# A change to a kernel

A Trainium2 kernel in raw Bass. Each change is traced through the code before it is run; then its result is given, and at the end why.

## The inputs

The reference program's inputs, by name, type and shape:

~~~text
L0_attn_hidden_states: float32 [8, 512, 256]
L0_attn_w_kv_d: float32 [256, 32]
L0_attn_w_q_d: float32 [256, 32]
L0_attn_w_k_u: float32 [32, 128]
L0_attn_w_q_u: float32 [32, 128]
L0_attn_w_v_u: float32 [32, 256]
L0_attn_w_rope_k: float32 [256, 128]
L0_attn_w_rope_q: float32 [32, 128]
L0_attn_w_o: float32 [256, 256]
L0_ffn_Wa: float32 [256, 768]
L0_ffn_Wp: float32 [256, 256]
L0_ffn_w_std: float32 [16]
L0_ffn_w_rec: float32 [16]
L1_attn_Wq: float32 [256, 2048]
L1_attn_Wk: float32 [256, 2048]
L1_attn_Wv: float32 [256, 2048]
L1_attn_Wo: float32 [2048, 256]
L1_attn_betas: float32 [1, 16, 1, 128]
L1_ffn_ln_gamma: float32 [256]
L1_ffn_ln_beta: float32 [256]
L1_ffn_spline_bases: float32 [64, 4, 16]
L1_ffn_spline_slopes: float32 [64, 4, 16]
L1_ffn_output_scale: float32 [64]
~~~

## The kernel

This version passes the check below. Parts that the changes do not touch are left out, as marked.

~~~python
import math
from contextlib import ExitStack
import numpy as np
import concourse.bass as bass
from concourse import mybir
F32 = mybir.dt.float32
BF16 = mybir.dt.bfloat16
ALU = mybir.AluOpType
ACT = mybir.ActivationFunctionType
AXX = mybir.AxisListType.X
P = 128
B, S, HID = 8, 512, 256
NBLK = S // P
KC = HID // P
H, HD = 16, 16
# ... lines 16 to 19 left out
GH = 4
NG = H // GH
NPART = 3
Q_SLOT = (0, 1, 2, 0, 1, 0)
K_SLOT = (0, 0, 0, 1, 1, 2)
STACK = len(Q_SLOT) * HD
# ... lines 26 to 28 left out
BIG = 1.0e30
# ... lines 30 to 35 left out
def shape_constants(phase):
    cols = {}
    parts = []
    def put(name, a):
        at = sum(x.shape[1] for x in parts)
        parts.append(a.astype(np.float32))
        cols[name] = (at, at + a.shape[1])
    r = np.arange(P)
    put("ident", np.eye(P))
    if phase == 1:
        seg = r // SEG
        ok = (seg[:, None] == seg[None, :]) & (r[None, :] <= r[:, None])
        put("mask_seg", np.where(ok, 0.0, -BIG))
# ... lines 49 to 66 left out
    put("mask_qk", np.where(r[None, :] > r[:, None], -BIG, 0.0))
    put("mask_kq", np.where(r[None, :] < r[:, None], -BIG, 0.0))
    one = np.zeros((P, GH))
    for h in range(GH):
        one[STACK + h * NPART:STACK + (h + 1) * NPART, h] = 1.0
# ... lines 72 to 79 left out
    def sb(self, name, shape, dt=F32):
        return self.ctx.enter_context(self.nc.sbuf_tensor(name, shape, dt))
# ... lines 82 to 105 left out
def spread(ap, shape):
    return ap.broadcast_to(shape)
def load_layer0(nc, sc, w, cst, col, A):
    with ExitStack() as ctx:
# ... lines 110 to 124 left out
        def _(sp):
            for dst, src in (
                (cst[:, :], A["consts0"]),
# ... lines 128 to 137 left out
                (hs[:, 0, :], A["w_std"].unsqueeze(0).broadcast_to([P, H])),
                (hs[:, 1, :], A["w_rec"].unsqueeze(0).broadcast_to([P, H])),
# ... lines 140 to 149 left out
        def _(dve):
# ... lines 151 to 156 left out
            link(nc.vector.tensor_copy(w["ident_b"][:, :], cst[:, slice(*col["ident"])]))
            nc.vector.tensor_copy(w["mask_qk"][:, :], cst[:, slice(*col["mask_qk"])])
            nc.vector.tensor_copy(w["mask_kq"][:, :], cst[:, slice(*col["mask_kq"])])
# ... lines 160 to 179 left out
            link(nc.vector.tensor_scalar(hs[:, 5, :], hs[:, 4, :], -1.0, 1.0, ALU.mult, ALU.add))
            link(nc.vector.tensor_tensor(hs[:, 4, :], hs[:, 4, :], hs[:, 3, :], ALU.mult))
            link(nc.vector.tensor_tensor(hs[:, 5, :], hs[:, 5, :], hs[:, 3, :], ALU.mult))
            std, swap, keep = (spread(hs[:, n, :].unsqueeze(2), [P, H, HH]) for n in (2, 4, 5))
            for k in range(KC):
                q_std, k_std, q_low, k_low = (heads(wa[:, k, at:at + P]) for at in (0, P, 2 * P + HID, 3 * P + HID))
                q_out, k_out = heads(w["q_f"][:, k, :]), heads(w["k_f"][:, k, :])
                link(nc.vector.tensor_tensor(q_out[:, :, 0:HH], q_std, std, ALU.mult))
                link(nc.vector.tensor_tensor(k_out[:, :, 0:HH], k_std, std, ALU.mult))
                for out, swapped, kept in ((q_out, k_low, q_low), (k_out, q_low, k_low)):
                    link(nc.vector.tensor_tensor(out[:, :, HH:HD], swapped, swap, ALU.mult))
                    link(nc.vector.tensor_tensor(hs2[:, :, :], kept, keep, ALU.mult))
                    link(nc.vector.tensor_tensor(out[:, :, HH:HD], out[:, :, HH:HD], hs2[:, :, :], ALU.add))
def project_layer0(nc, ps, seen, w, cst, col, A, parts_dram, v_dram):
    with ExitStack() as ctx:
# ... lines 195 to 251 left out
        def _(pool):
# ... lines 253 to 256 left out
            def inv_std(turn, p):
                wait_apart(pool, var_ready, upto(turn, p, 1, 1), seen)
                nc.gpsimd.tensor_scalar(rstd[:, :], mv[:, :, 1], EPS, None, ALU.add).then_inc(eps_added, 1)
                wait_apart(pool, eps_added, upto(turn, p, 1, 1), seen)
                nc.gpsimd.tensor_tensor(rstd[:, :], rstd[:, :], power[:, :], ALU.pow).then_inc(rstd_ready, 1)
            def batch(turn, p, last):
                if not last:
                    inv_std(turn, p + 1)
                for n, tensor in enumerate(ORDER):
                    if tensor < 2:
                        wait_apart(pool, rope_terms, upto(turn, p, 2, tensor + 1), seen)
                        nc.gpsimd.tensor_tensor(full[tensor][:, :, :], rc[:, :, :], rs[:, :, :], ALU.add).then_inc(rope_full, 1)
                    wait_apart(pool, hi_ready, upto(turn, p, 4, n + 1), seen)
                    nc.gpsimd.tensor_tensor(rest[tensor][:, :, :], full[tensor][:, :, :], part[tensor][:, 0, :, :], ALU.subtract).then_inc(rest_ready, 1)
                    wait_apart(pool, mid_ready, upto(turn, p, 4, n + 1), seen)
                    nc.gpsimd.tensor_tensor(part[tensor][:, 2, :, :], rest[tensor][:, :, :], part[tensor][:, 1, :, :], ALU.subtract).then_inc(lo_ready, 1)
# ... lines 273 to 322 left out
        def _(dve):
            def normalise(turn, p):
# ... lines 325 to 334 left out
                for k in range(NBLK):
                    last = nc.vector.tensor_scalar(xn[:, k, :], x[:, k, :], mv[:, k, 0:1], rstd[:, k:k + 1], ALU.subtract, ALU.mult)
                last.then_inc(xn_ready, 1)
            def batch(turn, p, last):
# ... lines 339 to 341 left out
                for n in range(2):
                    at = 4 * n
# ... lines 344 to 346 left out
                    for f in range(NHALF):
                        nc.vector.tensor_tensor(rc[:, f, :], ps[:, at + f, :], cst[:, slice(*col["rope_c"])], ALU.mult)
                        done = nc.vector.tensor_tensor(rs[:, f, :], ps[:, at + 2 + f, :], cst[:, slice(*col["rope_s"])], ALU.mult)
                    done.then_inc(rope_terms, 1)
            by_pairs(dve, normalise, batch)
        @block.tensor
        def _(pe):
            ident = cst[:, slice(*col["ident"])]
            def product(out, pairs):
                for n, (lhsT, rhs) in enumerate(pairs):
                    last = nc.tensor.matmul(out, lhsT, rhs, start=(n == 0), stop=(n == len(pairs) - 1))
                return last
            def turn_x(turn, p):
                pe.wait_ge(xn_ready, upto(turn, p, 1, 1))
                for c in range(KC):
                    for k in range(NBLK):
                        last = nc.tensor.transpose(ps[:, 4 + c, k * P:(k + 1) * P], xn[:, k, c * P:(c + 1) * P], ident)
                last.then_inc(xt_psum, 1)
            def latent(turn, p):
                pe.wait_ge(xt_ready, upto(turn, p, 1, 1))
                product(ps[0:2 * LAT, 6, :], [(w["d"][:, c, :], xT[p % PAR][:, c, :]) for c in range(KC)]).then_inc(d_psum, 1)
            def values(turn, p, kind):
                for k in range(NBLK):
                    blk = slice(k * P, (k + 1) * P)
                    if kind == ATTN:
                        pairs = [(dT[p][LAT:2 * LAT, blk], w["v_a"][LAT:2 * LAT, :])]
                    else:
                        pairs = [(xT[p][:, c, blk], w["v_f"][:, c, :]) for c in range(KC)]
                    last = product(ps[:, 2 * kind + k // 2, (k % 2) * HID:(k % 2 + 1) * HID], pairs)
                    if k % 2:
                        last.then_inc(v_psum, 1)
            def start(turn, p):
                turn_x(turn, p)
                latent(turn, p)
            def batch(turn, p, last):
                for n, name in enumerate(("q_f", "k_f")):
                    if n:
                        pe.wait_ge(d_ready, upto(turn, p, 1, 1))
                    for f in range(NHALF):
                        done = product(ps[:, 4 + 2 * n + f, :],
                                       [(w[name][:, c, f * P:(f + 1) * P], xT[p][:, c, :]) for c in range(KC)])
                    done.then_inc(ffn_psum, 1)
                if not (early(turn) and p == 0):
                    pe.wait_ge(v_ready, upto(turn, p, 4, 0))
                for f in range(NHALF):
                    cols = slice(f * P, (f + 1) * P)
                    product(ps[:, f, :], [(w["q_a"][:, cols], dT[p][0:LAT, :])])
                    done = product(ps[:, 2 + f, :], [(w["q_b"][:, cols], dT[p][0:LAT, :])])
                done.then_inc(rope_psum, 1)
                pe.wait_ge(ffn_full, upto(turn, p, 2, 2))
                for f in range(NHALF):
                    cols = slice(f * P, (f + 1) * P)
                    rope = [(w["kr_a"][:, c, cols], xT[p][:, c, :]) for c in range(KC)]
                    product(ps[:, 4 + f, :], [(w["k_a"][LAT:2 * LAT, cols], dT[p][LAT:2 * LAT, :])] + rope)
                    done = product(ps[:, 6 + f, :], [(w["kr_b"][:, c, cols], xT[p][:, c, :]) for c in range(KC)])
                done.then_inc(rope_psum, 1)
                pe.wait_ge(rope_terms, upto(turn, p, 2, 1))
                values(turn, p, ATTN)
                if not last:
                    pe.wait_ge(rope_terms, upto(turn, p, 2, 2))
                    turn_x(turn, p + 1)
                values(turn, p, FFN)
                if not last:
                    latent(turn, p + 1)
            by_pairs(pe, start, batch)
def attend_layer0(nc, ps, w, cst, col, parts_dram, v_dram, o_dram):
    NSLOT = 8
    NOUT = 4
    NU = B * NG * 2
    START = [sum(S - j * P for j in range(k)) for k in range(NBLK + 1)]
    QUAD = P // GH
    S_CHUNKS = ((0, 0, 4), (1, 0, 2), (1, 2, 2), (2, 0, 1), (2, 1, 1), (2, 2, 1), (2, 3, 1), (3, 0, 1), (3, 1, 1), (3, 2, 1), (3, 3, 1))
    N_S = len(S_CHUNKS)
    E_CHUNKS = ((0, 0, 2), (0, 2, 2), (1, 0, 2), (1, 2, 2), (2, 0, 4), (3, 0, 4))
    N_E = len(E_CHUNKS)
    S_AT = ((0, 1), (2, 3), (4, 5), (6, 7), (8, 9), (10,))
    MAX_AT, PV_AT = 1, 2
    N_LOAD = 7
    with ExitStack() as ctx:
        t = Scope(nc, ctx)
        qs = [t.sb(f"a_q{n}", [P, GH, S], BF16) for n in range(NSLOT)]
        ks = [t.sb(f"a_k{n}", [P, GH, S], BF16) for n in range(NSLOT)]
# ... lines 429 to 435 stand in the diff
        s_ready, s_taken = t.sem("score_ready"), t.sem("score_taken")
        mt_ready, m_placed = (t.sem("max_" + n) for n in ("turned", "placed"))
        st_ready, exp_done = t.sem("turned_score_ready"), t.sem("prob_ready")
# ... lines 439 to 445 stand in the diff
        @block.sync
        def _(sp):
            def load(u):
                at, slot = u // 2, u % NSLOT
                q, k = parts_dram[2 * (u % 2)], parts_dram[2 * (u % 2) + 1]
                heads = slice(at * GH, (at + 1) * GH)
                row = 0
                for m in (NPART, NPART - 1, NPART - 2):
                    sp.dma_start(qs[slot][row:row + m * HD, :, :],
                                 q[0:m, :, heads, :].rearrange("a d h n -> (a d) h n")).then_inc(loaded[slot], 16)
                    one = NPART - m
                    sp.dma_start(ks[slot][row:row + m * HD, :, :].rearrange("p h n -> p (h n)"),
                                 k[one:one + 1, :, heads, :].rearrange("a d h n -> a d (h n)").broadcast_to([m, HD, GH * S])).then_inc(loaded[slot], 16)
                    row += m * HD
                sp.dma_start(vs[slot][:, :, :, :].rearrange("p k h c -> p (k h c)"), v_dram[u % 2][at, :, :]).then_inc(loaded[slot], 16)
            for u in range(NSLOT):
                load(u)
            for u in range(NU - NSLOT):
                sp.wait_ge(pv_ready, u + 1)
                load(u + NSLOT)
        @block.gpsimd
        def _(pool):
            def store(u):
                pool.wait_ge(o_taken, u + 1)
                for h in range(GH):
                    pool.dma_start(o_dram[u % 2][u // 2 * GH + h, :, :],
                                   ot[u % NOUT][h * QUAD:h * QUAD + HD + 1, :]).then_inc(o_stored[u % NOUT], 16)
            for u in range(NU):
                store(u)
            for n in range(NOUT):
                pool.wait_ge(o_stored[n], NU // NOUT * GH * 16)
        @block.tensor
        def _(pe):
            pe.wait_ge(m_step, PRESET)
            def score(u, c):
                slot, (k, h0, n), at = u % NSLOT, S_CHUNKS[c], u * N_S + c
                if c == 0:
                    pe.wait_ge(loaded[slot], (u // NSLOT + 1) * (16 * N_LOAD))
                if at >= 2:
# ... lines 485 to 495 stand in the diff
                    last = nc.tensor.transpose(mt(k * P, (k + 1) * P), mp[:, k * GH:(k + 1) * GH, :].rearrange("p h m -> p (h m)"),
                                               w["ident_b"][:, :])
                last.then_inc(mt_ready, 1)
            def turned_score(u, c):
                slot, (k, h0, n), at = u % NSLOT, E_CHUNKS[c], u * N_E + c
                if c == 0:
                    pe.wait_ge(m_placed, u + 1)
                if at >= 2:
                    pe.wait_ge(exp_done, at - 1)
                wide = S - k * P
                each = S // wide
                for lo in range(0, n, each):
                    bank, heads = 2 * (at % 2) + lo // each, min(each, n)
                    for h in range(heads):
                        nc.tensor.matmul(ps[:, bank, h * wide:(h + 1) * wide], ks[slot][0:STACK + MROWS, h0 + lo + h, k * P:(k + 1) * P],
                                         qs[slot][0:STACK + MROWS, h0 + lo + h, k * P:S], start=(h == 0), stop=False, skip_group_check=True)
                    diagonal = ps[:, bank, 0:heads * wide].rearrange("p (h c) -> p h c", h=heads)[:, :, 0:P]
                    last = nc.tensor.matmul(diagonal, w["ident_b"][:, :], w["mask_kq"][:, :].unsqueeze(1).broadcast_to([P, heads, P]),
                                            start=False, stop=True, skip_group_check=True)
                last.then_inc(st_ready, 1)
            def values(u, k):
                slot = u % NSLOT
                if k == 0:
                    pe.wait_ge(exp_done, N_E * (u + 1))
                    if u:
                        pe.wait_ge(o_taken, u)
                for h in range(GH):
                    last = nc.tensor.matmul(ps[h * QUAD:h * QUAD + HD + 1, 6, k * P:S], vs[slot][:, k, h, :],
                                            pt[u % 2][:, h, START[k]:START[k + 1]], start=(k == 0), stop=(k == NBLK - 1),
                                            skip_group_check=True)
                if k == NBLK - 1:
                    last.then_inc(pv_ready, 1)
            for u in range(2):
                for c in range(N_S):
                    score(u, c)
                if u == 0:
                    turn_max(0)
            for u in range(NU):
                for c in range(N_E):
                    turned_score(u, c)
                    if c == MAX_AT and u + 1 < NU:
                        turn_max(u + 1)
                    if u and c >= PV_AT:
                        values(u - 1, c - PV_AT)
                    if u + 2 < NU:
                        for i in S_AT[c]:
                            score(u + 2, i)
            for k in range(NBLK):
                values(NU - 1, k)
        @block.scalar
        def _(act):
            def copy_max(u):
                act.wait_ge(mt_ready, u + 1)
                nc.scalar.activation(qs[u % NSLOT][STACK:STACK + MROWS, :, :], mt(0, S).unsqueeze(1).broadcast_to([MROWS, GH, S]),
                                     ACT.Copy).then_inc(m_placed, 1)
            def take_out(u):
                if u >= NOUT:
                    act.wait_ge(o_stored[u % NOUT], GH * 16 * (u // NOUT))
                act.wait_ge(pv_ready, u + 1)
                nc.scalar.activation(ot[u % NOUT][:, :], ps[:, 6, :], ACT.Copy).then_inc(o_taken, 1)
            copy_max(0)
            for u in range(NU):
                for c, (k, h0, n) in enumerate(E_CHUNKS):
                    at = u * N_E + c
                    act.wait_ge(st_ready, at + 1)
                    if c == 0 and u >= 2:
                        act.wait_ge(pv_ready, u - 1)
                    wide = S - k * P
                    banks = n * wide // S if wide <= S // 2 else n
                    src = ps[:, 2 * (at % 2):2 * (at % 2) + banks, :]
                    src = src.rearrange("p b (h c) -> p (b h) c", c=wide) if wide <= S // 2 else src[:, :, 0:wide]
                    nc.scalar.activation(pt[u % 2][:, h0:h0 + n, START[k]:START[k + 1]], src, ACT.Exp, scale=float(HD) ** -0.5).then_inc(exp_done, 1)
                    if c == 1 and u >= 2:
                        take_out(u - 2)
                    if c == MAX_AT + 1 and u + 1 < NU:
                        copy_max(u + 1)
            take_out(NU - 2)
            take_out(NU - 1)
# ... lines 574 to 579 stand in the diff
                    cst[STACK:STACK + MROWS, slice(*col["own_max"])].unsqueeze(2).broadcast_to([MROWS, GH, S]))
            last.then_inc(m_step, 1)
            for u in range(NU):
# ... lines 583 to 594 stand in the diff
                nc.vector.tensor_tensor(mp[:, :, 2], mrest[:, :], mp[:, :, 1], ALU.subtract).then_inc(m_step, 1)
def tokens(ap, b):
    return ap[bass.ds(b, 1), :, :].rearrange("a (k p) c -> p (a k) c", p=P)
def gate_layer0(nc, ps, seen, w, cst, col, A, o_dram, inv_dram, x1_dram):
    N_LOAD = 4 * KC
    with ExitStack() as ctx:
        t = Scope(nc, ctx)
        x, x1 = ([t.sb(f"g_{n}{p}", [P, NBLK, HID]) for p in range(PAR)] for n in ("x", "x1"))
        oT, sums = ([[t.sb(f"g_{n}{p}{kind}", [P, KC, S]) for kind in range(2)] for p in range(PAR)] for n in ("oT", "sum"))
        all_sums = t.sb("g_all_sums", [P, 2, S])
        e = [t.sb(f"g_e{p}", [P, 2 * S]) for p in range(PAR)]
        g = [t.sb(f"g_g{p}", [P, 2 * S]) for p in range(PAR)]
        sums_in, inverted, inverse_out = (t.sem("g_" + n) for n in ("sums_in", "inverted", "inverse_out"))
        loaded, x_in, x1_out = ([t.sem(f"g_{n}{p}") for p in range(PAR)] for n in ("loaded", "x_in", "x1_out"))
        scaled, projected, gated, x1_ready = (t.sem("g_" + n) for n in ("scaled", "projected", "gated", "x1_ready"))
        sig_ready, by_gate = t.sem("g_sig_ready"), t.sem("g_by_gate")
        block = ctx.enter_context(nc.Block())
        @block.sync
        def _(sp):
            def load_x(turn, p):
                sp.dma_start(x[p % PAR][:, :, :], tokens(A["x"], turn * PAR + p)).then_inc(x_in[p % PAR], 16)
            def load(turn, p):
                b, q = turn * PAR + p, p % PAR
                for kind in (ATTN, FFN):
                    for c in range(KC):
                        heads = o_dram[kind][bass.ds(b * H + c * (P // HD), P // HD), :, :]
                        sp.dma_start(oT[q][kind][:, c, :], heads[:, 0:HD, :]).then_inc(loaded[q], 16)
                        sp.dma_start(sums[q][kind][:, c, :],
                                     inv_dram[kind][bass.ds(b * H + c * (P // HD), P // HD), :]
                                     .unsqueeze(1).broadcast_to([P // HD, HD, S])).then_inc(loaded[q], 16)
            def store(turn, p):
                sp.wait_ge(x1_ready, upto(turn, p, 1, 1))
                sp.dma_start(tokens(x1_dram, turn * PAR + p), x1[p][:, :, :]).then_inc(x1_out[p], 16)
            for kind in (ATTN, FFN):
                sp.dma_start(all_sums[:, kind, :], o_dram[kind][:, HD:HD + 1, :].rearrange("h a n -> h (a n)")).then_inc(sums_in, 16)
            for kind in (ATTN, FFN):
                sp.wait_ge(inverted, kind + 1)
                sp.dma_start(inv_dram[kind], all_sums[:, kind, :]).then_inc(inverse_out, 16)
            sp.wait_ge(inverse_out, 32)
            for p in range(PAR):
                load(0, p)
                load_x(0, p)
            with sp.Fori(0, B // PAR - 1) as turn:
                for p in range(PAR):
                    sp.wait_ge(projected, upto(turn, p, 2, 2))
                    load(turn, p + PAR)
                    store(turn, p)
                    load_x(turn, p + PAR)
            for p in range(PAR):
                store(B // PAR - 1, p)
                sp.wait_ge(x1_out[p], B // PAR * 16)
        @block.gpsimd
        def _(pool):
            def scale(turn, p):
                wait_apart(pool, loaded[p % PAR], (turn + p // PAR) * (16 * N_LOAD) + 16 * N_LOAD, seen)
                for kind in (ATTN, FFN):
                    nc.gpsimd.tensor_tensor(oT[p % PAR][kind][:, :, :], oT[p % PAR][kind][:, :, :],
                                            sums[p % PAR][kind][:, :, :], ALU.mult).then_inc(scaled, 1)
            def batch(turn, p, last):
                if not last:
                    scale(turn, p + 1)
                if not early(turn):
                    wait_apart(pool, x1_out[p], turn * 16, seen)
                wait_apart(pool, x_in[p], turn * 16 + 16, seen)
                wait_apart(pool, gated, upto(turn, p, 1, 1), seen)
                nc.gpsimd.tensor_tensor(x1[p][:, :, :].rearrange("p k c -> p (k c)"), x[p][:, :, :].rearrange("p k c -> p (k c)"),
                                        g[p][:, :], ALU.add).then_inc(x1_ready, 1)
            by_pairs(pool, scale, batch)
        @block.tensor
        def _(pe):
            def batch(turn, p, last):
                for kind in (ATTN, FFN):
                    pe.wait_ge(scaled, upto(turn, p, 2, kind + 1))
                    if kind == 0 and not early(turn):
                        pe.wait_ge(x1_ready, upto(turn, p, 1, 1 - PAR))
                    wo = w["o_a"] if kind == ATTN else w["o_f"]
                    for k in range(NBLK):
                        for c in range(KC):
                            last_mm = nc.tensor.matmul(ps[:, 4 * p + 2 * kind + k // 2, (k % 2) * HID:(k % 2 + 1) * HID],
                                                       oT[p][kind][:, c, k * P:(k + 1) * P], wo[:, c, :], start=(c == 0), stop=(c == KC - 1))
# ... lines 675 to 685 left out
        def _(dve):
# ... lines 687 to 689 left out
            def batch(turn, p, last):
                s_ps, y_ps = (ps[:, at:at + 2, :].rearrange("p k n -> p (k n)") for at in (4 * p, 4 * p + 2))
# ... lines 692 to 694 left out
                nc.vector.tensor_tensor(g[p][:, :], y_ps, e[p][:, :], ALU.mult).then_inc(by_gate, 1)
                dve.wait_ge(by_gate, upto(turn, p, 1, 1))
                nc.vector.tensor_tensor(g[p][:, :], s_ps, g[p][:, :], ALU.mult).then_inc(gated, 1)
            by_pairs(dve, None, batch)
def recur_layer1(nc, ps, seen, col, A, x1_dram, s1_dram):
    NGRP = 4
    NPAIR = NSEG // 2
    WB = DK + 1
    with ExitStack() as ctx:
        t = Scope(nc, ctx)
        cst = t.sb("cst1", [P, A["consts1"].shape[1]])
# ... lines 706 to 710 left out
        ident_b = t.sb("m_ident_b", [P, P], BF16)
# ... lines 712 to 726 left out
        at = [t.sb(f"m_at{g}", [P, GH, S]) for g in range(NGRP)]
        pr = t.sb("m_pr", [P, NPAIR, P])
        prT = t.sb("m_prT", [P, S])
        negm, psum_, prec = t.sb("m_negm", [P, NPAIR]), t.sb("m_psum", [P, NPAIR]), t.sb("m_prec", [P, NPAIR])
# ... lines 731 to 768 left out
        def khalf(s):
            return slice(SEG * (s % 2), SEG * (s % 2) + SEG)
        def qhalf(s):
            return khalf(s + 1)
        def region(lo, hi, part=slice(0, P)):
# ... lines 774 to 785 left out
        def _(sp):
            sp.dma_start(xs[:, :, :], tokens(x1_dram, 0)).then_inc(x_in, 16)
            sp.dma_start(cst[:, :], A["consts1"]).then_inc(w_in, 16)
            with nc.allow_non_contiguous_dma(reason="2048 words, once"):
                sp.dma_start(share[:, 0, :], A["betas"].rearrange("a h b p -> p (a h b)")).then_inc(w_in, 16)
            for g in range(NGRP):
                cols = slice(g * GH * DK, (g + 1) * GH * DK)
# ... lines 793 to 810 left out
        def _(pool):
            nc.gpsimd.memset(power[:, :], -0.5).then_inc(power_set, 1)
            pool.wait_ge(power_set, 1)
            def inv_std(b):
                wait_apart(pool, var_ready, b + 1, seen)
                nc.gpsimd.tensor_scalar(rstd[:, :], mv[:, :, 1], EPS, None, ALU.add).then_inc(eps_added, 1)
# ... lines 817 to 821 left out
            def normalise(m, h):
                pool.wait_ge(rs_ready, m.upto(GH, h + 1))
                p = pr
                nc.gpsimd.tensor_tensor(p[:, :, :], p[:, :, :], prec[:, :].unsqueeze(2).broadcast_to([P, NPAIR, P]), ALU.mult).then_inc(pn_ready, 1)
# ... lines 826 to 837 left out
        def _(pe):
            ident = cst[:, slice(*col["ident"])]
# ... lines 840 to 851 left out
            def project(m, h, bank, c):
                if h == 0 and bank == 2 and c == 0:
                    pe.wait_ge(w_in, group_in(m.g))
                    pe.wait_ge(xt_ready, m.b + 1)
                if c == 0 and not (m.first and h == 0):
                    pe.wait_ge(qk_ready, m.upto(2 * GH, 2 * h + bank - 3))
                weights = wq if bank == 2 else wk
                last = nc.tensor.matmul(ps[:, bank, :], weights[:, c, m.head(h) * DK:(m.head(h) + 1) * DK], xT[:, c, :],
# ... lines 860 to 862 left out
            def project_v(m, k, bank):
                product(ps[:, bank, :], [(xT[:, c, k * P:(k + 1) * P], wv[:, c, m.g * GH * DK:(m.g + 1) * GH * DK])
                                         for c in range(KC)]).then_inc(v_psum, 1)
            PROJECT_FIRST = ((2, 0), (2, 1), (3, 0))
            def turn_keys(m, h):
# ... lines 868 to 871 left out
                for p in range(NPAIR):
                    blk = slice(p * P, (p + 1) * P)
                    last = nc.tensor.transpose(ps[:, 5, blk], sk[:, blk], ident)
                last.then_inc(kn_psum, 1)
            def score(m, h):
# ... lines 877 to 879 left out
                nc.tensor.matmul(ps[:, 6, :].rearrange("p (a c) -> p a c", a=NPAIR), ident_b[:, :],
                                 mask_b[:, :].unsqueeze(1).broadcast_to([P, NPAIR, P]), start=True, stop=False, skip_group_check=True)
                for s in range(NSEG):
                    seg = slice(s * SEG, (s + 1) * SEG)
                    last = nc.tensor.matmul(ps[khalf(s), 6, seg], qT[:, seg], kT[:, seg],
                                            start=False, stop=(s >= NSEG - 2), skip_group_check=True)
# ... lines 886 to 893 left out
            def local(m, h):
                pe.wait_ge(pt_ready, m.upto(GH, h + 1))
                pe.wait_ge(v_ready, m.upto(NBLK, NBLK))
                for p in range(NPAIR):
                    blk = slice(p * P, (p + 1) * P)
# ... lines 899 to 918 left out
            def turn_read(o, h, bank):
                pe.wait_ge(read_done, o.upto(NREAD, NREAD))
                for p in range(NPAIR):
                    last = nc.tensor.transpose(ps[:, bank, p * P:(p + 1) * P], am[o.par][:, p, h, :], ident)
                last.then_inc(am_psum, 1)
            def emit(o, j):
# ... lines 925 to 927 left out
                heads = at[o.g][:, :, :].rearrange("p h (r j) -> p (h r) j", j=NJ)
# ... lines 929 to 932 left out
            def window(n, m, o):
                for s in range(NSEG):
# ... lines 935 to 950 left out
                    if m is not None:
                        if s % 2 == 0:
                            for bank, c in PROJECT_FIRST:
                                project(m, s // 2, bank, c)
# ... lines 955 to 989 left out
                if n is not None and m is None:
                    pe.wait_ge(acc_ready, n.upto(1, 0))
                    for h, bank in enumerate(END_BANKS):
                        turn_read(n, h, bank)
# ... lines 994 to 1001 left out
        def _(act):
# ... lines 1003 to 1012 left out
            def take_v(m, k, bank):
                act.wait_ge(v_psum, m.upto(NBLK, k + 1))
                nc.scalar.activation(v[m.par][:, k, :, :].rearrange("p h c -> p (h c)"), ps[:, bank, :], ACT.Copy).then_inc(v_ready, 1)
# ... lines 1016 to 1018 left out
            def probabilities(m, h):
                act.wait_ge(max_ready, m.upto(GH, h + 1))
                for p in range(NPAIR):
                    last = nc.scalar.activation(pr[:, p, :], ps[:, 6, p * P:(p + 1) * P], ACT.Exp,
                                                bias=negm[:, p:p + 1], scale=float(DK) ** -0.5, accum_out=psum_[:, p:p + 1])
# ... lines 1024 to 1027 left out
            def take_local(m, h):
                act.wait_ge(bt_psum, m.upto(GH, h + 1))
                nc.scalar.activation(at[m.g][:, h, :], ps[:, 7, :], ACT.Copy, scale=share[:, 1, m.head(h):m.head(h) + 1]).then_inc(bt_ready, 1)
# ... lines 1031 to 1074 left out
        def _(dve):
            def normalise_x(b):
                dve.wait_ge(rstd_ready, b + 1)
                for k in range(NBLK):
                    last = nc.vector.tensor_scalar(xs[:, k, :], xs[:, k, :], mv[:, k, 0:1], rstd[:, k:k + 1], ALU.subtract, ALU.mult)
# ... lines 1080 to 1092 left out
            def sigma(m, h):
# ... lines 1094 to 1097 left out
                nc.vector.scalar_tensor_tensor(sg[m.par][h][:, :, 1:3, :].rearrange("p a b c -> p a (b c)"), pairs(qT), 1.0,
                                               pairs(eq), ALU.add, ALU.max).then_inc(sigq_ready, 1)
# ... lines 1100 to 1102 left out
                nc.vector.scalar_tensor_tensor(sk[:, :], kT[:, :], 1.0, ek[:, :], ALU.add, ALU.max).then_inc(sigk_ready, 1)
            def maximum(m, h):
                dve.wait_ge(sc_ready, m.upto(GH, h + 1))
                nc.vector.tensor_reduce(negm[:, :], ps[:, 6, :].rearrange("p (a c) -> p a c", a=NPAIR), AXX, ALU.max, negate=True).then_inc(max_raw, 1)
                dve.wait_ge(max_raw, m.upto(GH, h + 1))
                nc.vector.tensor_scalar(negm[:, :], negm[:, :], float(DK) ** -0.5, None, ALU.mult).then_inc(max_ready, 1)
# ... lines 1109 to 1116 left out
            def change(n, s):
# ... lines 1118 to 1127 left out
                nc.vector.tensor_tensor(delta[s % 2][half, :, 0:DK], region(0, DK, half), rd[half, :].unsqueeze(2).broadcast_to([SEG, GH, DK]), ALU.mult).then_inc(tmp_ready, 1)
                dve.wait_ge(tmp_ready, n.upto(NUPD - 1, s))
                nc.vector.tensor_tensor(delta[s % 2][half, :, 0:DK], v[n.par][half, s // 2, :, :], delta[s % 2][half, :, 0:DK], ALU.subtract).then_inc(delta_ready, 1)
            def update(n, s):
                dve.wait_ge(u_ready, n.upto(NUPD, s + 1))
                dve.wait_ge(mem_ready, n.upto(NSEG, s + 1))
                nc.vector.tensor_tensor(mem[:, :, :], region(0, WB), mem[:, :, :], ALU.add).then_inc(mem_ready, 1)
            def add_read(o, h, bank):
                dve.wait_ge(am_psum, o.upto(GH, h + 1))
                dve.wait_ge(bt_ready, o.upto(GH, h + 1))
                read = ps[:, bank, :].rearrange("p (a b c) -> p a b c", a=NPAIR, b=2)
                sum_ = at[o.g][:, h, :].rearrange("p (a b c) -> p a b c", a=NPAIR, b=2)
                for i in range(2):
                    last = nc.vector.scalar_tensor_tensor(sum_[:, :, i, :], read[:, :, 1 - i, :], share[:, 0, o.head(h):o.head(h) + 1],
                                                          sum_[:, :, i, :], ALU.mult, ALU.add)
                last.then_inc(at_ready, 1)
            def window(n, m, o):
# ... lines 1145 to 1169 left out
                if n is not None and m is None:
                    for h, bank in enumerate(END_BANKS):
                        add_read(n, h, bank)
            def prologue():
# ... lines 1174 to 1181 left out
                nc.vector.tensor_copy(ident_b[:, :], cst[:, slice(*col["ident"])])
                nc.vector.tensor_copy(mask_b[:, :], cst[:, slice(*col["mask_seg"])]).then_inc(preset, 1)
                nc.vector.tensor_scalar(se[:, :], share[:, 0, :], -1.0, 80.0, ALU.mult, ALU.min).then_inc(share_clip, 1)
                dve.wait_ge(share_exp, 1)
                link(nc.vector.tensor_scalar(se[:, :], se[:, :], 1.0, None, ALU.add))
                link(nc.vector.reciprocal(share[:, 0, :], se[:, :]))
                nc.vector.tensor_scalar(share[:, 1, :], share[:, 0, :], -1.0, 1.0, ALU.mult, ALU.add).then_inc(share_ready, 1)
# ... lines 1189 to 1191 left out
def mix_layer1(nc, ps, seen, col, A, x1_dram, s1_dram, out):
# ... lines 1193 to 1195 left out
    with ExitStack() as ctx:
        t = Scope(nc, ctx)
        cst = t.sb("cst2", [P, A["consts2"].shape[1]])
# ... lines 1199 to 1251 left out
        def _(sp):
# ... lines 1253 to 1255 left out
            for dst, src in ((gamma, A["gamma"]), (beta, A["beta"])):
                sp.dma_start(dst[:, :], src.unsqueeze(0).broadcast_to([P, HID])).then_inc(norm_in, 16)
            load(0, 1)
            for dst, src in (
                (cst[:, :], A["consts2"]),
                (slopes[:, :, :].rearrange("p a g -> p (a g)"), A["slopes"].rearrange("(o t) j g -> o (t j g)", o=1).broadcast_to([P, NTILE * SLICE * GRID])),
                (table[:, 0:SLICE * GRID], A["bases"].rearrange("t j g -> t (j g)")),
                (table[:, SLICE * GRID:2 * SLICE * GRID], A["slopes"].rearrange("t j g -> t (j g)")),
                (table[:, 2 * SLICE * GRID:2 * SLICE * GRID + 1], A["oscale"].unsqueeze(1)),
# ... lines 1265 to 1272 left out
        def _(pool):
# ... lines 1274 to 1276 left out
            def inputs(turn, p):
                for n in range(2):
                    wait_apart(pool, var_ready, upto(turn, p, 2, n + 1), seen)
                    nc.gpsimd.tensor_scalar(rstd[:, :], mv[:, :, 1], EPS, None, ALU.add).then_inc(pool_step, 1)
# ... lines 1281 to 1284 left out
                nc.gpsimd.tensor_tensor(x[:, :, :], x[:, :, :], gamma[:, :].unsqueeze(1).broadcast_to([P, NBLK, HID]), ALU.mult).then_inc(pool_step, 1)
                wait_apart(pool, pool_step, upto(turn, p, 3, 3), seen)
                nc.gpsimd.tensor_tensor(x[:, :, :], x[:, :, :], beta[:, :].unsqueeze(1).broadcast_to([P, NBLK, HID]), ALU.add).then_inc(xf_ready, 1)
# ... lines 1288 to 1292 left out
        def _(pe):
            ident = cst[:, slice(*col["ident"])]
# ... lines 1295 to 1304 left out
        def _(act):
            def inputs(turn, p):
                act.wait_ge(xn_ready, upto(turn, p, 1, 1))
                nc.scalar.activation(xn_all[:, bass.ds(turn * PAR + p, 1), :], flat(xn).unsqueeze(1), ACT.Copy).then_inc(xn_copied, 1)
# ... lines 1309 to 1312 left out
            def batch(turn, p, last):
# ... lines 1314 to 1317 left out
                nc.scalar.activation(hot_all[:, b, :], hot[:, :].unsqueeze(1), ACT.Copy).then_inc(hot_copied, 1)
# ... lines 1319 to 1326 left out
        def _(dve):
            nc.vector.memset(least[:, :], BIG)
            nc.vector.memset(most[:, :], -BIG)
# ... lines 1330 to 1337 left out
            def normalised(turn, p, dst, x, n, sem):
                dve.wait_ge(var_ready, upto(turn, p, 2, n + 1))
                dve.wait_ge(rstd_ready, upto(turn, p, 2, n + 1))
                for k in range(NBLK):
                    done = nc.vector.tensor_scalar(dst[:, k, :], x[:, k, :], mv[:, k, 0:1], rstd[:, k:k + 1], ALU.subtract, ALU.mult)
# ... lines 1343 to 1356 left out
            def batch(turn, p, last):
# ... lines 1358 to 1362 left out
                nc.vector.tensor_tensor(a[:, :, :], sg[:, :, :], want[:, :].unsqueeze(1).broadcast_to([P, NBLK, HID]), ALU.mult).then_inc(agreed, 1)
                dve.wait_ge(agreed, upto(turn, p, 1, 1))
                link(nc.vector.tensor_reduce(ts[:, :], a[:, :, :].rearrange("p k (t j) -> p (k t) j", j=SLICE), AXX, ALU.add))
                link(nc.vector.tensor_reduce(cs[:, :], ts[:, :].rearrange("p (c t) -> p c t", t=PER_CLUSTER), AXX, ALU.add))
                link(nc.vector.scalar_tensor_tensor(cs[:, :], cs[:, :], float(NCLUSTER), cst[:, slice(*col["cluster"])], ALU.mult, ALU.subtract))
                link(nc.vector.tensor_reduce(top[:, :], per_block(cs[:, :]), AXX, ALU.max))
                link(nc.vector.tensor_tensor(per_block(ch[:, :]), per_block(cs[:, :]), top[:, :].unsqueeze(2).broadcast_to([P, NBLK, NCLUSTER]), ALU.is_equal))
                if not last:
                    inputs(turn, p + 1, 1)
                link(nc.vector.scalar_tensor_tensor(ts[:, :], ts[:, :], float(PER_CLUSTER), cst[:, slice(*col["in_cluster"])], ALU.mult, ALU.subtract))
                tiles = ts[:, :].rearrange("p (c t) -> p c t", t=PER_CLUSTER)
                link(nc.vector.scalar_tensor_tensor(tiles, ch[:, :].unsqueeze(2).broadcast_to([P, NBLK * NCLUSTER, PER_CLUSTER]), 1000.0, tiles, ALU.mult, ALU.add))
                link(nc.vector.tensor_reduce(top[:, :], per_block(ts[:, :]), AXX, ALU.max))
# ... lines 1376 to 1378 left out
                nc.vector.tensor_tensor(per_block(hot[:, :]), per_block(ts[:, :]), top[:, :].unsqueeze(2).broadcast_to([P, NBLK, NTILE]), ALU.is_equal).then_inc(hot_ready, 1)
# ... lines 1380 to 1382 left out
                link(nc.vector.tensor_tensor(a[:, :, :].rearrange("p k (t j) -> p (k t) j", j=SLICE), xf[p][:, :, :].rearrange("p k (t j) -> p (k t) j", j=SLICE),
                                             hot[:, :].unsqueeze(2).broadcast_to([P, NT, SLICE]), ALU.mult))
                nc.vector.tensor_scalar(pen[:, :], hot[:, :], -BIG, BIG, ALU.mult, ALU.add)
                link(nc.vector.tensor_reduce(sl[:, :].rearrange("p (k j) -> p k j", k=NBLK), a[:, :, :].rearrange("p k (t j) -> p k j t", j=SLICE), AXX, ALU.add))
                nc.vector.tensor_copy(sl_all[:, bass.ds(turn * PAR + p, 1), :], sl[:, :].unsqueeze(1))
                nc.vector.tensor_reduce(ends[:, 0, :], per_block(sl[:, :]), AXX, ALU.min)
                link(nc.vector.tensor_reduce(ends[:, 1, :], per_block(sl[:, :]), AXX, ALU.max))
                nc.vector.tensor_tensor(per_block(lo[:, :]), per_block(hot[:, :]), ends[:, 0, :].unsqueeze(2).broadcast_to([P, NBLK, NTILE]), ALU.mult)
                link(nc.vector.tensor_tensor(per_block(hi[:, :]), per_block(hot[:, :]), ends[:, 1, :].unsqueeze(2).broadcast_to([P, NBLK, NTILE]), ALU.mult))
                nc.vector.tensor_tensor(lo[:, :], lo[:, :], pen[:, :], ALU.add)
                link(nc.vector.tensor_tensor(hi[:, :], hi[:, :], pen[:, :], ALU.subtract))
# ... lines 1394 to 1396 left out
            def start(turn, p):
# ... lines 1398 to 1400 left out
                nc.vector.tensor_reduce(want[:, :], slopes[:, :, :], AXX, ALU.add).then_inc(want_step, 1)
# ... lines 1402 to 1429 left out
        def _(pe):
            pe.wait_ge(ends_ready, 2)
            for n in range(2):
                done = nc.tensor.transpose(ps[0:NTILE, 1, n * P:(n + 1) * P], ends64[:, n, :], cst[:, slice(*col["ident"])])
# ... lines 1434 to 1446 left out
        def _(act):
            def place(turn, p):
                if not early(turn, p):
                    act.wait_ge(tab_psum, upto(turn, p, 1, 1 - PAR))
                nc.scalar.activation(hotT[p % PAR][:, :].unsqueeze(1), hotT_all[:, bass.ds(turn * PAR + p, 1), :], ACT.Copy).then_inc(hot_placed, 1)
# ... lines 1452 to 1462 left out
        def _(pool):
            def shift(turn, p):
                x = flat(w2[p % PAR])
                wait_apart(pool, splined, upto(turn, p, 1, 1), seen)
                nc.gpsimd.tensor_tensor(x, x, xn_all[:, bass.ds(turn * PAR + p, 1), :].rearrange("p a n -> p (a n)"), ALU.add).then_inc(shifted, 1)
            def batch(turn, p, last):
# ... lines 1469 to 1473 left out
                nc.gpsimd.tensor_tensor(x[:, :, :], x[:, :, :], s1[p][:, :, :], ALU.mult).then_inc(shared, 1)
                wait_apart(pool, shared, upto(turn, p, 1, 1), seen)
                nc.gpsimd.tensor_tensor(x[:, :, :], x[:, :, :], xs[p][:, :, :], ALU.add).then_inc(mixed, 1)
            by_pairs(pool, shift, batch)
        @block.vector
        def _(dve):
            for n, (src, op) in enumerate(((least, ALU.min), (most, ALU.max))):
                nc.vector.tensor_reduce(ends64[:, n, :], src[:, :].rearrange("p (k t) -> p t k", k=NBLK), AXX, op).then_inc(ends_ready, 1)
            dve.wait_ge(ends_psum, 1)
            for n, op in enumerate((ALU.min, ALU.max)):
                nc.vector.tensor_reduce(table[:, LEAST + n:LEAST + n + 1], ps[0:NTILE, 1, n * P:(n + 1) * P], AXX, op).then_inc(table_ready, 1)
            def four(ap):
                return ap.rearrange("p (k j) -> p k j", j=SLICE)
            def each(ap):
                return ap.unsqueeze(2).broadcast_to([P, NBLK, SLICE])
            def spline(turn, p):
# ... lines 1490 to 1495 left out
                nc.vector.tensor_tensor(four(sl[:, :]), sl_all[:, b, :].rearrange("p a (k j) -> p (a k) j", j=SLICE), each(least_t), ALU.subtract)
                link(nc.vector.tensor_tensor(rng[:, :], most_t, least_t, ALU.subtract))
                link(nc.vector.tensor_scalar(rng[:, :], rng[:, :], 1e-8, None, ALU.add))
                link(nc.vector.reciprocal(rng[:, :], rng[:, :]))
                link(nc.vector.tensor_tensor(four(sl[:, :]), four(sl[:, :]), each(rng[:, :]), ALU.mult))
                link(nc.vector.tensor_scalar(sl[:, :], sl[:, :], 0.0, U_MAX, ALU.max, ALU.min))
                link(nc.vector.tensor_scalar(sl[:, :], sl[:, :], float(GRID), None, ALU.mult))
                link(nc.vector.tensor_tensor(d[:, :, :], sl[:, :].unsqueeze(2).broadcast_to([P, NBLK * SLICE, GRID]),
                                             cst[:, col["grid"][0]:col["grid"][0] + GRID].unsqueeze(1).broadcast_to([P, NBLK * SLICE, GRID]), ALU.subtract))
                nc.vector.tensor_tensor(cells(val), got[:, :, SLOPES:SLOPES + SLICE * GRID], cells(d), ALU.mult)
                link(nc.vector.tensor_scalar(ge[:, :, :], d[:, :, :], 0.0, None, ALU.is_ge))
                nc.vector.scalar_tensor_tensor(in_[:, :, :], d[:, :, :], 1.0, ge[:, :, :], ALU.is_lt, ALU.mult)
                link(nc.vector.tensor_tensor(cells(val), got[:, :, BASES:BASES + SLICE * GRID], cells(val), ALU.add))
                link(nc.vector.tensor_tensor(val[:, :, :], val[:, :, :], in_[:, :, :], ALU.mult))
                link(nc.vector.tensor_reduce(dl[:, :], val[:, :, :], AXX, ALU.add))
                link(nc.vector.tensor_tensor(four(dl[:, :]), four(dl[:, :]), each(scale), ALU.mult))
                nc.vector.tensor_tensor(w2[q][:, :, :].rearrange("p k (t j) -> p k t j", j=SLICE),
                                        hot_all[:, b, :].rearrange("p a (k t) -> p (a k) t", k=NBLK).unsqueeze(3).broadcast_to([P, NBLK, NTILE, SLICE]),
                                        four(dl[:, :]).unsqueeze(2).broadcast_to([P, NBLK, NTILE, SLICE]), ALU.mult).then_inc(splined, 1)
                link.close()
            def batch(turn, p, last):
# ... lines 1517 to 1519 left out
                nc.vector.tensor_tensor(w1[p][:, :, :], w1[p][:, :, :], w2[p][:, :, :], ALU.mult).then_inc(gated, 1)
            by_pairs(dve, spline, batch)
def recurrent_d2_kernel(nc, A, cst_cols, cols1, cols2, out):
    with ExitStack() as ctx:
        t = Scope(nc, ctx)
        ps = ctx.enter_context(nc.psum_tensor("ps", [P, 8, S], F32))
# ... lines 1526 to 1535 left out
        cst = mids.sb("cst0", [P, A["consts0"].shape[1]])
        with ExitStack() as early:
            e = Scope(nc, early)
            for name, shape, dt in (
                ("o_a", [P, KC, HID], F32), ("o_f", [P, KC, HID], F32),
                ("ident_b", [P, P], BF16), ("mask_qk", [P, P], BF16), ("mask_kq", [P, P], BF16),
# ... lines 1542 to 1549 left out
            load_layer0(nc, e, w, cst, cst_cols, A)
            project_layer0(nc, ps, seen, w, cst, cst_cols, A, parts_dram, v_dram)
        attend_layer0(nc, ps, w, cst, cst_cols, parts_dram, v_dram, o_dram)
        gate_layer0(nc, ps, seen, w, cst, cst_cols, A, o_dram, inv_dram, x1_dram)
# ... lines 1554 to 1564 left out
def kernel(**inputs):
# ... lines 1566 to 1572 left out
    for long, short in _INS.items():
        a = np.ascontiguousarray(inputs[long])
        arrays[f"in_{short}"] = a
        A[short] = nc.dram_tensor(f"in_{short}", a.shape, mybir.dt.from_np(a.dtype), kind="ExternalInput").ap()
    for name, a in (("consts0", consts0), ("consts1", consts1), ("consts2", consts2)):
        arrays["in_" + name] = a
        A[name] = nc.dram_tensor("in_" + name, a.shape, F32, kind="ExternalInput").ap()
# ... lines 1580 to 1583 left out
~~~

## The check

Each version is built for the chip and then run in the instruction-level simulator with its race detector on. The run must end, and the outputs must be finite and agree with the reference within bounds. A version can fail by a data race, a semaphore race, a deadlock, NaN or inf, wrong values, a read of memory that it has not written, or a refusal by the build. The simulator fills memory that was never written with NaN and refuses most reads of bytes that still belong to an earlier tile. The race detector takes semaphore waits and drains, with what follows from them, as order. Queue order serves between TensorE's matmuls and transposes, except in the row-tile case below; on another engine it does not order a compute instruction's write after an earlier compute instruction's read, whatever the distance. It also counts as data races, when nothing orders them, two engines on one PSUM bank and 32-partition quadrant, reads included; two matmuls from different row tiles of one tiling mode into one bank and quadrant; and two Pool instructions in which different Q7 cores both read or both write the same 16 partitions, the cores being counted from each operand's start partition. A wait on an engine's compute instruction covers its earlier compute instructions. Most reads of SBUF or PSUM bytes last written under another tensor's name are refused, padding included.

## Change 1, to the kernel above

~~~diff
--- before.py
+++ after.py
@@ -429,7 +429,9 @@
         vs = [t.sb(f"a_v{n}", [P, NBLK, GH, HD + 1]) for n in range(NSLOT)]
         pt = [t.sb(f"a_p{n}", [P, GH, START[NBLK]]) for n in range(2)]
         ot = [t.sb(f"a_o{n}", [P, S]) for n in range(NOUT)]
-        negm = t.sb("a_negm", [P, NBLK * GH])
+        rowmax = t.sb("a_rowmax", [P, NBLK * GH])
+        behind = t.sb("a_behind", [P, S])
+        masked = t.sb("a_masked", [P, GH * START[NBLK]], BF16)
         mrest = t.sb("a_mrest", [P, NBLK * GH])
         mp = t.sb("a_mp", [P, NBLK * GH, NPART], BF16)
         loaded = [t.sem(f"a_loaded{n}") for n in range(NSLOT)]
@@ -439,7 +441,7 @@
         pv_ready, o_taken = t.sem("out_ready"), t.sem("out_taken")
         o_stored = [t.sem(f"out_stored{n}") for n in range(NOUT)]
         m_step = t.sem("max_step")
-        PRESET, N_STEP = 2, 4
+        PRESET, N_STEP = 4, 4
         block = ctx.enter_context(nc.Block())
         def mt(lo, hi):
             return ps[STACK:STACK + MROWS, 7, lo // 2:hi // 2].bitcast(BF16)
@@ -485,11 +487,9 @@
                     pe.wait_ge(s_taken, at - 1)
                 bank, wide = 4 + at % 2, (k + 1) * P
                 for h in range(n):
-                    nc.tensor.matmul(ps[:, bank, h * wide:(h + 1) * wide], qs[slot][0:STACK, h0 + h, k * P:(k + 1) * P],
-                                     ks[slot][0:STACK, h0 + h, 0:wide], start=(h == 0), stop=False, skip_group_check=True)
-                diagonal = ps[:, bank, 0:n * wide].rearrange("p (h c) -> p h c", h=n)[:, :, k * P:wide]
-                nc.tensor.matmul(diagonal, w["ident_b"][:, :], w["mask_qk"][:, :].unsqueeze(1).broadcast_to([P, n, P]),
-                                 start=False, stop=True, skip_group_check=True).then_inc(s_ready, 1)
+                    last = nc.tensor.matmul(ps[:, bank, h * wide:(h + 1) * wide], qs[slot][0:STACK, h0 + h, k * P:(k + 1) * P],
+                                            ks[slot][0:STACK, h0 + h, 0:wide], start=(h == 0), stop=(h == n - 1), skip_group_check=True)
+                last.then_inc(s_ready, 1)
             def turn_max(u):
                 pe.wait_ge(m_step, PRESET + N_STEP * (u + 1))
                 for k in range(NBLK):
@@ -574,6 +574,9 @@
         @block.vector
         def _(dve):
             nc.vector.memset(ps[:, 6, :], 0.0).then_inc(m_step, 1)
+            nc.vector.memset(behind[:, 0:S - P], 0.0).then_inc(m_step, 1)
+            nc.vector.tensor_copy(behind[:, S - P:S], cst[:, slice(*col["mask_qk"])]).then_inc(m_step, 1)
+            dve.wait_ge(m_step, 3)
             for n in range(NSLOT):
                 last = nc.vector.tensor_copy(
                     ks[n][STACK:STACK + MROWS, :, :],
@@ -583,12 +586,15 @@
                 for c, (k, h0, n) in enumerate(S_CHUNKS):
                     at, wide = u * N_S + c, (k + 1) * P
                     dve.wait_ge(s_ready, at + 1)
-                    nc.vector.tensor_reduce(negm[:, k * GH + h0:k * GH + h0 + n], ps[:, 4 + at % 2, 0:n * wide].rearrange("p (h c) -> p h c", h=n),
-                                            AXX, ALU.max, negate=True).then_inc(s_taken, 1)
+                    for h in range(n):
+                        to = GH * P * k * (k + 1) // 2 + (h0 + h) * wide
+                        last = nc.vector.tensor_tensor_reduce(masked[:, to:to + wide], ps[:, 4 + at % 2, h * wide:(h + 1) * wide], behind[:, S - wide:S],
+                                                              1.0, -BIG, ALU.add, ALU.max, accum_out=rowmax[:, k * GH + h0 + h:k * GH + h0 + h + 1])
+                    last.then_inc(s_taken, 1)
                 dve.wait_ge(s_taken, N_S * (u + 1))
-                nc.vector.tensor_copy(mp[:, :, 0], negm[:, :]).then_inc(m_step, 1)
+                nc.vector.tensor_scalar(mp[:, :, 0], rowmax[:, :], -1.0, None, ALU.mult).then_inc(m_step, 1)
                 dve.wait_ge(m_step, PRESET + N_STEP * u + 1)
-                nc.vector.tensor_tensor(mrest[:, :], negm[:, :], mp[:, :, 0], ALU.subtract).then_inc(m_step, 1)
+                nc.vector.scalar_tensor_tensor(mrest[:, :], rowmax[:, :], -1.0, mp[:, :, 0], ALU.mult, ALU.subtract).then_inc(m_step, 1)
                 dve.wait_ge(m_step, PRESET + N_STEP * u + 2)
                 nc.vector.tensor_copy(mp[:, :, 1], mrest[:, :]).then_inc(m_step, 1)
                 dve.wait_ge(m_step, PRESET + N_STEP * u + 3)
~~~

### Trace

**Step 1. The diff, hunk by hunk.**
- Hunk 1 drops `negm` and adds `rowmax` [128,16] fp32, `behind` [128,512] fp32 and `masked` [128, GH*START[NBLK]] bf16.
- Hunk 2 raises `PRESET` from 2 to 4, which shifts every `m_step` wait.
- Hunk 3 removes the mask matmul from `score`. `s_ready` moves to the last score matmul, whose stop is now `h == n - 1`. Banks 4 and 5 are touched.
- Hunk 4 has VectorE fill `behind` (two `m_step` increments) and then wait for 3.
- Hunk 5 replaces the chunk reduction with one `tensor_tensor_reduce` per head, reading PSUM and `behind` and writing `masked` and `rowmax`. The negation moves into the `mp[:, :, 0]` and `mrest` instructions.

**Step 2. Sizes and space.** `START` is 0, 512, 896, 1152, 1280, so `masked` has 4*1280 = 5120 columns, or 10240 bytes per partition. `behind` adds 2048 bytes, and `rowmax` replaces `negm` at 64 bytes. Visible large tensors: `qs` and `ks` are 8*4096 bytes each, 65536 together. `vs` is 8*1088 = 8704, `pt` 2*20480 = 40960 and `ot` 4*2048 = 8192. These make 123392 bytes, and 135680 with the new ones. The Trainium skill's SBUF page gives about 208 KiB usable. The lifetimes of the weights and the width of `cst0` are partly left out, so the total cannot be formed, but the visible part leaves some 75 KiB.

**Step 3. Do the score matmuls still fill PSUM properly?** For chunk (0,0,4), `wide` is 128: heads write columns 0:128, 128:256, 256:384, 384:512 of bank 4. Head 0 has `start=True` and clears the bits of the whole bank; heads 1 to 3 have start False on disjoint columns whose bits are clear, so they overwrite. For (1,0,2), `wide` is 256 and two heads fill 512 columns. For (3,3,1), one matmul has both start and stop and writes 512 columns. The PSUM page states this disjoint-column idiom as valid. Heads before the last keep stop False. That flag has no effect on hardware by the same page, and `skip_group_check=True` stands on each matmul. The columns read, `h * wide:(h + 1) * wide`, are exactly those written.

**Step 4. Does removing the mask matmul break a wait?** It carried `s_ready`; that increment now sits on `last`, once per chunk. `dve.wait_ge(s_ready, at + 1)` still counts chunks: 1 for the first, 11 at the end of u=0. Matmuls complete in issue order, so the last one covers the earlier heads.

**Step 5. Counting `m_step`.** The memset of bank 6 gives 1, the memset of `behind` 2, the copy 3, and the last copy into `ks` 4. PE begins with `pe.wait_ge(m_step, PRESET)`, which is 4, so it still follows the bank 6 memset and the `own_max` copies. For u=0 the four steps are 5, 6, 7, 8; the waits are 4+0+1 = 5, then 6, then 7, and `turn_max(0)` waits for 8. For u=1 the increments end at 12, the value `turn_max(1)` awaits. In the middle, u=7, the base is 32 and the end 36. All increments come from VectorE, so no wait can be met by another engine's increment. `dve.wait_ge(m_step, 3)` needs only earlier VectorE instructions, so it cannot block.

**Step 6. Who writes `behind` before its reads?** Columns 0:384 come from the memset and 384:512 from `cst`'s `mask_qk`; the two are disjoint. Both are covered by the wait for 3 before any reduction. `cst` is still in use in this phase through `own_max`, and `load_layer0` has already read its `mask_qk` columns. The slice `behind[:, S - wide:S]` is 384:512 for k=0, 256:512 for k=1 and 0:512 for k=3. Its final 128 columns meet score columns `k * P:wide`, the diagonal block. The mask falls where the removed matmul put it.

**Step 7. Do writes into `masked` or `rowmax` overlap without order?** `to` for k=0 is 0, 128, 256, 384. For k=1 it starts at 512 with step 256, for k=2 at 1536 with step 384, and for k=3 at 3072 with step 512. The last end is 5120, the bound, so no two heads overlap within a unit. Across units, `dve.wait_ge(s_taken, N_S * (u + 1))` waits for every reduction of u before unit u+1 writes again. `rowmax` column `k * GH + h0 + h` covers 0 to 15 once each, so the later reads find every column written. Its readers are steps one and two of the unit. The wait `PRESET + N_STEP * u + 2` covers both before the next unit overwrites it; this closes the write-after-read question.

**Step 8. Release of banks 4 and 5.** `s_taken` is on the last head's reduction, once per chunk, and covers earlier heads. Score `at` waits for `at - 1`, so bank 4 for at=2 waits for s_taken 1, the end of chunk 0. At at=351 the wait is 350, the end of chunk 349 in the same bank 5. VectorE and PE therefore never share a bank here, and the other traffic uses banks 0 to 3, 6 and 7.

**Step 9. Operands.** Each reduction has one PSUM input and one SBUF input, which satisfies the one-PSUM-input rule. All start at partition 0. `masked` is an SBUF output, so the PSUM write-width rule does not apply, and every bf16 offset is aligned. `accum_out` is fp32 [P,1]. Could a low-precision check object to bf16 `masked`? The reduced value goes to an fp32 tensor, and the reduction is a maximum. The Trainium skill does not say how `tensor_tensor_reduce` orders its arguments; 1.0, -BIG, add, max reads as scale, initial value and two operations. The build risk stays there, with no printed line showing a refusal.

**Step 10. Values.** The masked sum is about -1e30 above the diagonal, finite in fp32 and bf16. Each row has its diagonal element, so the maximum is a real score. `mp0` is the bf16 of -max, `mrest` is -max - mp0, then `mp1` and `mp2` as before: the same three-part split. Even a rounded maximum would move numerator and denominator together, since `vs` has HD+1 columns per head and the output keeps a sum row. `w["mask_qk"]` is merely unused.

**Step 11. The write to `mp` for the next unit against PE's transposes.** PE issues `turn_max(u)` before the last scores of unit u+1. For u=0 it precedes all scores of unit 1. The `s_ready` wait for unit u+1 therefore covers those transposes before VectorE's negating `tensor_scalar` writes `mp[:, :, 0]`.

**Step 12. Weighing.** No order, count or value fault is found. The riskiest new access is the repeated write of `rowmax` and `masked`, closed by the `s_taken` wait and the `m_step` wait for step two. What remains is whether the builder accepts the new instruction in this form. The forecast is that the version passes, with a refusal by the build as the next possibility.

Verdict before the run: it passes the check (chance of passing: 77 in 100).

### Result

The version passed the check. It also gave the right result on a Trainium2 chip.

## Why change 1 passed

A near version failed with a data race:

~~~text
RaceCondition: Single-core race (core 0)
WRITE(a_masked) without proper synchronization with prior op WRITE(a_masked) which is DVE instruction #215, but this WRITE is only synchronized with DVE instructions through #214.
Prior Instruction I-9080 : DVE TENSOR_TENSOR_REDUCE_ADD_MAX wait:S[score_ready]>=1 out=[dt.float32@a_masked_set:[[512, 128], [1, 128]], dt.float32@a_rowmax_set:[[16, 128], [1, 1]]] in=[dt.float32@ps_set+2048:[[4096, 128], [1, 128]], dt.float32@a_behind_set+384:[[512, 128], [1, 128]], -1000000000000000000000000000000, 1] isa_opcode=174 verify=True op_name=TENSOR_TENSOR_REDUCE_ADD_MAX rd1_en=True subdim=0 shape=CustomDveShape.TTSS imm2=0.0 row=1 perf_max=0 stateful=False 
[cut]
~~~

From that version to this one:

~~~diff
--- before.py
+++ after.py
@@ -432,5 +432,5 @@
         rowmax = t.sb("a_rowmax", [P, NBLK * GH])
         behind = t.sb("a_behind", [P, S])
-        masked = t.sb("a_masked", [P, S])
+        masked = t.sb("a_masked", [P, GH * START[NBLK]], BF16)
         mrest = t.sb("a_mrest", [P, NBLK * GH])
         mp = t.sb("a_mp", [P, NBLK * GH, NPART], BF16)
@@ -588,5 +588,6 @@
                     dve.wait_ge(s_ready, at + 1)
                     for h in range(n):
-                        last = nc.vector.tensor_tensor_reduce(masked[:, 0:wide], ps[:, 4 + at % 2, h * wide:(h + 1) * wide], behind[:, S - wide:S],
+                        to = GH * P * k * (k + 1) // 2 + (h0 + h) * wide
+                        last = nc.vector.tensor_tensor_reduce(masked[:, to:to + wide], ps[:, 4 + at % 2, h * wide:(h + 1) * wide], behind[:, S - wide:S],
                                                               1.0, -BIG, ALU.add, ALU.max, accum_out=rowmax[:, k * GH + h0 + h:k * GH + h0 + h + 1])
                     last.then_inc(s_taken, 1)
~~~

The easiest place to break is the scratch output of the per-head reductions. One chunk issues up to four `tensor_tensor_reduce` instructions back to back on VectorE, and only the last carries `s_taken`, so no wait separates the heads.

The near version wrote `masked[:, 0:wide]` for every head. Its message names a prior write of `a_masked`, instruction I-9080, #215, with `S[score_ready]>=1`, `a_rowmax` at column 0 and `a_behind_set+384`: head 0 of chunk (0,0,4). The later write, synchronised only through #214, is cut off; it is likely head 1 of that chunk.

Here `to = GH * P * k * (k + 1) // 2 + (h0 + h) * wide` gives each head its own columns: 0, 128, 256, 384 for k=0, then from 512, 1536 and 3072, ending at 5120, the width of `masked`. Reuse comes only in the next unit, after `dve.wait_ge(s_taken, N_S * (u + 1))`.

The deciding rule, that two writes of the same bytes on VectorE need a wait or an explicit drain between them, comes from the message and the check's text. No printed line reads `masked`, so the near version's overlap would probably spoil no result; not run on a chip. The rest holds: `behind` is written before `dve.wait_ge(m_step, 3)`, and `rowmax` has one column per block and head.

The trace in hindsight. The forecast was right. Step 7 decided it: it computed the `to` ranges and found that "no two heads overlap within a unit", then closed reuse across units with the `s_taken` wait. The near version fails exactly where those ranges coincide. Step 12, in naming the closing lines, gives the two waits and leaves out the offset that separates heads inside a unit. Step 9's reading of how the instruction orders its arguments was a guess, and it said so; the build, the check and the chip run settle it, and the message's operation name with `-1000000000000000000000000000000, 1` agrees with that reading. Step 2 could not form the total, because some lines are left out; the build settles that the tensors fit.

To carry over. When one reduction is split into several VectorE instructions with a scratch output, check that output as well as the accumulator: instructions with no wait or explicit drain between them need disjoint bytes, even if nothing reads the scratch, and reuse needs a wait or an explicit drain.
